# A change to a kernel

A Trainium2 kernel in Tile. Each change is traced through the code before it is run; then its result is given, and at the end why.

## The inputs

From the reference program:

~~~python
kernel_name = 'mk_conv_attn_hybrid_d2_conv_nchw256_c1d509'
~~~

The reference program's inputs, by name, type and shape:

~~~text
x: float32 [8, 256, 32, 32]
L0_conv_wq: float32 [4, 64, 64]
L0_conv_wk: float32 [4, 64, 64]
L0_conv_wv: float32 [4, 64, 64]
L0_conv_w_off_dw: float32 [64, 1, 6, 6]
L0_conv_b_off_dw: float32 [64]
L0_conv_w_off_pw: float32 [2, 64]
L0_conv_cpb_w1: float32 [64, 2]
L0_conv_cpb_b1: float32 [64]
L0_conv_cpb_w2: float32 [64, 64]
L0_conv_cpb_b2: float32 [64]
L0_conv_cpb_w3: float32 [1, 64]
L0_conv_cpb_b3: float32 [1]
L0_conv_w_out: float32 [256, 256]
L0_conv_b_out: float32 [256]
L1_attn_q_weight: float32 [256, 256]
L1_ffn_router_w: float32 [8, 256]
L1_ffn_w1: float32 [8, 256, 256]
L1_ffn_b1: float32 [8, 256]
L1_ffn_w2: float32 [8, 256, 256]
L1_ffn_b2: float32 [8, 256]
~~~

## The kernel

This version passes the check below. Parts that the changes do not touch are left out, as marked.

~~~python
from contextlib import ExitStack
import numpy as np
import concourse.bass as bass
import concourse.tile as tile
from concourse import mybir
from concourse._compat import with_exitstack
F32 = mybir.dt.float32
I32 = mybir.dt.int32
AF = mybir.ActivationFunctionType
ALU = mybir.AluOpType
AX = mybir.AxisListType
PSUM = bass.MemoryType.PSUM
P = 128
C = 256
H = W = 32
N = H * W
NJ = 64
KS = 6
E = 8
Q = 256
EPS = 1e-5
LARGE, SMALL = 256, 128
def tiles_of(slots):
    return (2 * N + E * (slots - 1)) // slots
TILES = tiles_of(SMALL) + 1
ROWS = max(tiles_of(LARGE) * LARGE, TILES * SMALL)
_PAR = [
    ("wq", 256), ("wk", 256), ("wv", 256), ("wo", 512), ("w2", 128), ("z3", 47),
    ("dw", 36), ("dwb", 1), ("pw", 4), ("w1x", 1), ("w1y", 1), ("cb1", 1), ("cb2", 1), ("cb3", 1),
    ("bo", 2), ("rw", 64),
]
_CST = [
    ("ident", 128), ("gavg", 128), ("base", 128), ("basef", 128),
    ("gq", 1), ("cx", 1), ("cy", 8), ("rev", 8),
    ("one", 1), ("before", 128), ("full", 8), ("upto", E * E), ("tiles", TILES), ("form", 12),
]
def _columns(spec):
    at, out = 0, {}
    for name, n in spec:
        out[name] = slice(at, at + n)
        at += n
    return out, at
PAR, NPAR = _columns(_PAR)
CST, NCST = _columns(_CST)
STEPS = 128
TURNS = STEPS // 2
def second_form(b, table, n):
    return n % 2 == 1
def in_order(tc, free):
    last, loose = {}, {}
    def after(ins, before):
        tc.add_manual_dep(
            ins, before.name,
            mybir.DependencyInfo(mybir.DependencyClass.NoSync, mybir.DependencyReason.DATA),
            reason="in order",
        )
    for ins in tc.nc.cur_bb.bb.instructions:
        before, others = last.get(ins.engine), loose.setdefault(ins.engine, [])
        if before is not None and (ins.name in free or not others):
            after(ins, before)
        if ins.name in free:
            others.append(ins)
        else:
            for other in others:
                after(ins, other)
            others.clear()
            last[ins.engine] = ins
@with_exitstack
def tile_conv_attn_hybrid(ctx: ExitStack, tc: tile.TileContext, x, par, qw, w1, w2_, cst, out):
    nc = tc.nc
    NB = x.shape[0]
    cpool = ctx.enter_context(tc.tile_pool(name="const", bufs=1))
    one = ctx.enter_context(tc.tile_pool(name="one", bufs=1))
    small = ctx.enter_context(tc.tile_pool(name="small", bufs=2))
    t8 = ctx.enter_context(tc.tile_pool(name="t8", bufs=7))
    t2 = ctx.enter_context(tc.tile_pool(name="t2", bufs=12))
    hpool = ctx.enter_context(tc.tile_pool(name="h", bufs=1))
    w1pool = ctx.enter_context(tc.tile_pool(name="w1", bufs=2))
    w2pool = ctx.enter_context(tc.tile_pool(name="w2", bufs=2))
    abpool = ctx.enter_context(tc.tile_pool(name="ab", bufs=2))
    dram = ctx.enter_context(tc.tile_pool(name="dram", bufs=3, space=bass.MemoryType.DRAM))
    ps_s = ctx.enter_context(tc.tile_pool(name="ps_s", bufs=1, space=PSUM))
    ps_h = ctx.enter_context(tc.tile_pool(name="ps_h", bufs=2, space=PSUM))
    ps_a = ctx.enter_context(tc.tile_pool(name="ps_a", bufs=1, space=PSUM))
    ps_m = ctx.enter_context(tc.tile_pool(name="ps_m", bufs=2, space=PSUM))
    def big(name):
        return t8.tile([P, 2, N], F32, tag="t8", name=name)
    def low(name, shape=(P, 2, Q)):
        return t2.tile(list(shape), F32, tag="t2", name=name)
    def psum(name):
        return ps_m.tile([P, 512], F32, tag="ps", name=name)
    def tokens(name):
        return big(name).rearrange("p a (m d) -> p (a m) d", d=C)
    still = ps_a.tile([P, 512], F32, tag="still", name="still")
# ... lines 95 to 99 left out
    def xin(b):
        return x[b].rearrange("(k p) h w -> p k (h w)", p=P)
    xb0 = big("xb")
    nc.sync.dma_start(out=xb0, in_=xin(0))
    cs = cpool.tile([P, NCST], F32, name="cs")
    nc.scalar.dma_start(out=cs, in_=cst)
    pr_ = cpool.tile([P, NPAR], F32, name="pr_")
    nc.scalar.dma_start(out=pr_, in_=par)
    qwt = cpool.tile([P, 2, C], F32, name="qwt")
    nc.sync.dma_start(out=qwt, in_=qw.rearrange("(k p) e -> p k e", p=P))
    def par_(name):
        return pr_[:, PAR[name]]
    def cst_(name):
        return cs[:, CST[name]]
    ident = cst_("ident")
    wq = par_("wq").rearrange("p (k o) -> p k o", k=2)
    wk = par_("wk").rearrange("p (k o) -> p k o", k=2)
    wv = par_("wv").rearrange("p (k o) -> p k o", k=2)
    wo = par_("wo").rearrange("p (k o) -> p k o", k=2)
    rw = par_("rw").rearrange("p (k e) -> p k e", k=2)
    base = cst_("base")
    rev = cst_("rev")
    pw = par_("pw")
    pwf = cpool.tile([P, 4, 32], F32, name="pwf")
    nc.vector.tensor_copy(pwf, pw.unsqueeze(2).to_broadcast([P, 4, 32]))
    frames = [cpool.tile([P, 36, 2, W + 2], F32, name=f"qp{n}") for n in range(2)]
    for qp in frames:
        nc.gpsimd.memset(qp, 0.0)
    c3s = [cpool.tile([P, 2, 2, 16], F32, name=f"c3{n}") for n in range(2)]
    for c3 in c3s:
        nc.gpsimd.memset(c3, 0.0)
    kvd = cpool.tile([P, 2, P], F32, name="kvd")
    nc.gpsimd.memset(kvd, 0.0)
    nw1y = cpool.tile([P, 1], F32, name="nw1y")
    nc.vector.tensor_scalar(nw1y, par_("w1y"), -1.0, None, ALU.mult)
    ncb2 = cpool.tile([P, 1], F32, name="ncb2")
    nc.vector.tensor_scalar(ncb2, par_("cb2"), -1.0, None, ALU.mult)
    lin_ = cpool.tile([P, 2], F32, name="lin_")
    lp = psum("lin")
    nc.tensor.matmul(lp[:, 0:1], lhsT=par_("w2"), rhs=par_("w1y"), start=True, stop=True)
    nc.vector.tensor_copy(lin_[:, 0:1], lp[:, 0:1])
    nc.vector.tensor_copy(lin_[:, 1:2], par_("cb2"))
    lp = psum("lin")
    nc.tensor.matmul(
        lp[:, 0:2], lhsT=par_("z3")[:, 15:16].to_broadcast([P, P]), rhs=lin_, start=True, stop=True
    )
    lin = cpool.tile([P, 2, 12], F32, name="lin")
    nc.vector.tensor_scalar(lin[:, 0], cst_("form"), lp[:, 0:1], None, ALU.mult)
    nc.vector.tensor_scalar(lin[:, 1], cst_("form"), lp[:, 1:2], par_("cb3"), ALU.mult, ALU.add)
    def inside(qp, k, h):
        return qp.rearrange("p (f r) k x -> p r f k x", f=4)[:, 4 * h : 4 * h + 4, :, k, 1 : W + 1]
    def halves(h):
        return slice(h * 512, (h + 1) * 512)
    def quarter(q):
        return slice(q * Q, (q + 1) * Q)
    def run(steps):
        for _ in steps:
            pass
    xss = [nc.dram_tensor(f"xs{n}", [ROWS, C], F32, kind="Internal").ap() for n in range(2)]
    power = cpool.tile([P, 8], F32, name="power")
    nc.vector.memset(power, -0.5)
    sents = set()
    zero = low("zero", (P, C))
    nc.vector.memset(zero, 0.0)
    run0, run1, run2 = (cpool.tile([P, 14, E], F32, name=f"run{n}") for n in range(3))
    for r in (run0, run1, run2):
        nc.vector.memset(r, 0.0)
    chosen = run0[:, 5:14]
    ends = cpool.tile([P, 9], F32, name="ends")
    nc.vector.memset(ends, 0.0)
    def prep(b, xb, st):
        qp = frames[b % 2]
        stats = small.tile([P, 2, 2, 6], F32, name="stats")
        mv = small.tile([P, 2, 2], F32, name="mv")
        gmean, dm = tiny[3][:, 0:2], tiny[3][:, 2:4]
        for k in range(2):
            for h in range(2):
                nc.vector.bn_stats(stats[:, k, h, :], xb[:, k, halves(h)])
            nc.vector.bn_aggr(mv[:, k, :], stats[:, k, :, :].rearrange("p h s -> p (h s)"))
            yield
        gm = psum("gm")
        nc.tensor.matmul(gm[:, 0:2], lhsT=cst_("gavg"), rhs=mv[:, :, 0], start=True, stop=True)
        nc.vector.tensor_copy(gmean, gm[:, 0:2])
        nc.vector.tensor_sub(dm, mv[:, :, 0], gm[:, 0:2])
        away = small.tile([P, 2], F32, name="away")
# ... lines 185 to 187 left out
        yield
        gv = psum("gv")
        nc.tensor.matmul(gv[:, 0:2], lhsT=cst_("gavg"), rhs=mv[:, :, 1], start=True, stop=True)
        grs = small.tile([P, 2], F32, name="grs")
        nc.vector.tensor_scalar(grs, gv[:, 0:2], EPS, None, ALU.add)
        yield
        nc.gpsimd.tensor_tensor(grs, grs, power[:, 0:2], ALU.pow)
        yield
        xn = xb
        for k in range(2):
            nc.vector.tensor_scalar(
                xn[:, k, :], xb[:, k, :], gmean[:, k : k + 1], grs[:, k : k + 1], ALU.subtract, ALU.mult
            )
            yield
        for k in range(2):
            for h in range(2):
                qs = psum("qs")
                nc.tensor.matmul(qs, lhsT=wq[:, k, :], rhs=xn[:, k, halves(h)], start=True, stop=True)
                nc.scalar.copy(inside(qp, k, h), qs.rearrange("p (r f x) -> p r f x", f=4, x=W))
            yield
        nonlocal convolving
# ... lines 209 to 221 left out
        oa = one.tile([P, 2, 8, 8], F32, name="oa")
# ... lines 223 to 237 left out
        gk = one.tile([P, 640], F32, name="gk")
# ... lines 239 to 248 left out
        ft = one.tile([P, 2 * NJ], F32, name="ft")
# ... lines 250 to 267 left out
        fd = dram.tile([2, NJ, P], F32, name="fd")
# ... lines 269 to 306 left out
        kv = psum("kv") if b else ps_h.tile([P, 2, 512], F32, tag="h2p", name="h2p")[:, 0, :]
# ... lines 308 to 329 left out
        kd = small.tile([P, 2, P], F32, name="kd")
        nc.vector.tensor_scalar(kd, kp[:, 0:256].rearrange("p (k j) -> p k j", k=2), 0.125, None, ALU.mult)
        vt = small.tile([P, 2, P], F32, name="vt")
# ... lines 333 to 337 left out
        st.update(kd=kd, vt=vt, qp=qp, c3=c3)
        yield
    def terms(b, k, h, part):
        number = 4 * k + 2 * h + part
        fd = sts[b]["fd"].rearrange("k (s r) f -> k r s f", r=2)
        ta = abpool.tile([P, 16, 2, 32], F32, name="ta")
        nb = abpool.tile([P, 16, 2, 16], F32, name="nb")
        nc_ = abpool.tile([P, 2, 8, 16], F32, name="nc")
# ... lines 346 to 352 left out
        def scale():
            nc.scalar.activation(taf, taf, AF.Identity, bias=par_("cb1"), scale=par_("w1x"))
            nc.scalar.activation(nbf, nbf, AF.Identity, scale=nw1y)
        def second():
            cps = [psum("cp") for _ in range(2)]
            for r, g in ((0, 0), (1, 1), (0, 1), (1, 0)):
                rs, gs = slice(64 * r, 64 * r + 64), slice(64 * g, 64 * g + 64)
                nc.tensor.matmul(
                    cps[r][gs, 0:128], lhsT=par_("w2")[rs, gs], rhs=nb[rs, 1::2, g, :],
                    start=True, stop=True, tile_position=(64 * r, 64 * g),
                )
            for r in range(2):
                nc.scalar.activation(
                    nc_[:, r].rearrange("p s y -> p (s y)"), cps[r][:, 0:128], AF.Identity, bias=ncb2,
                )
        def hold(half):
            nc.scalar.copy(held_nb[:, 4 * half : 4 * half + 4], nb[:, 8 * half + 1 : 8 * half + 8 : 2])
        return (ta, nb, nc_, b, number), scale, second, hold
    def first_layer(terms_, n):
        ta, nb, nc_, of, number = terms_
        h1 = hpool.tile([P, 2, 16, W], F32, name="h1", bufs=6)
        a = ta[:, n].unsqueeze(2).to_broadcast([P, 2, 16, W])
        b = nb[:, n].unsqueeze(3).to_broadcast([P, 2, 16, W])
        if second_form(of, number, n):
            b = held_nb[:, n // 2].unsqueeze(3).to_broadcast([P, 2, 16, W])
            nc.vector.tensor_tensor(h1, a, b, ALU.max)
            return h1, nc_[:, :, n // 2]
        nc.gpsimd.tensor_tensor(h1, a, b, ALU.subtract)
        return h1, None
    def rectify(h1, nc_):
        if nc_ is None:
            nc.scalar.activation(h1, h1, AF.Relu)
    def second_layer(h1, nc_):
        h2p = ps_h.tile([P, 2, 512], F32, tag="h2p", name="h2p")
# ... lines 387 to 392 left out
        h2 = hpool.tile([P, 2, 512], F32, name="h2", bufs=6)
# ... lines 394 to 401 left out
    def third_layer(st, k, h, part, h2s):
        if part == 0:
            st["sim"] = ps_s.tile([P, 512], F32, tag="sim", name="sim")
# ... lines 405 to 425 left out
    def softmax(st, k, h, ss, o, bank):
        ex = low("ex", (P, 4, 128))
        def each_head(src, op, name):
            part = small.tile([P, 32], F32, name=name + "p")
            nc.vector.tensor_reduce(part, src.rearrange("p c (j m) -> p (c j) m", m=16), AX.X, op)
            head = small.tile([P, 8], F32, name=name)
            nc.vector.tensor_reduce(
                head.rearrange("p (c g) -> p c g", g=2),
                part.rearrange("p (c q g) -> p c g q", q=4, g=2), AX.X, op,
            )
            return head
        def combine(src, head, op):
            for c in range(4):
                nc.vector.tensor_tensor(
                    ex[:, c].rearrange("p (q g m) -> p q g m", q=4, g=2),
                    src[:, c].rearrange("p (q g m) -> p q g m", q=4, g=2),
                    head[:, 2 * c : 2 * c + 2].unsqueeze(1).unsqueeze(3).to_broadcast([P, 4, 2, 16]), op,
                )
        def turn(src, name):
            tp = bank(name)
            for i in range(4):
                nc.tensor.transpose(tp[:, i * P : (i + 1) * P], src[:, i * P : (i + 1) * P], ident)
            return tp
# ... lines 449 to 457 left out
        at = low("at", (P, 512))
# ... lines 459 to 464 left out
    def statistics(src, mv):
        s6 = small.tile([P, 6], F32, name="ls6")
        nc.vector.bn_stats(s6, src)
        nc.vector.bn_aggr(mv, s6)
    def factors(mv, n):
        rs = small.tile([P, n], F32, name="lrs")
        nc.vector.tensor_scalar(rs, mv[:, :, 1], EPS, None, ALU.add)
        sh = small.tile([P, n], F32, name="lsh")
        nc.vector.tensor_scalar(sh, mv[:, :, 0], -1.0, None, ALU.mult)
        yield
        nc.gpsimd.tensor_tensor(rs, rs, power[:, 0:n], ALU.pow)
        nc.gpsimd.tensor_tensor(sh, sh, rs, ALU.mult)
        yield
        return rs, sh
    def normalize(src, dst, m0, by):
        rs, sh = by
        for m in range(rs.shape[1]):
            nc.scalar.activation(
                dst[:, m0 + m, :], src[:, m0 + m, :], AF.Identity, bias=sh[:, m : m + 1], scale=rs[:, m : m + 1]
            )
    def attention(b, st, o, rt):
        x = xres.pop(b)
        x1, tt, tn, qt = None, None, None, None
        def residual_bias(h):
            for k in range(2):
                xh = x[:, k, halves(h)]
                nc.scalar.activation(xh, xh, AF.Identity, bias=par_("bo")[:, k : k + 1])
        def to_query(h):
            nonlocal x1, tt, tn, qt
            if h == 0:
                x1 = tokens("x1")
            for pair in (2 * h, 2 * h + 1):
                wp = psum("wp").rearrange("p (u c) -> p u c", u=2)
                for u in range(2):
                    ts = slice((2 * pair + u) * P, (2 * pair + u + 1) * P)
                    for k in range(2):
                        nc.tensor.matmul(
                            wp[:, u, k * P : (k + 1) * P], lhsT=x[:, k, ts], rhs=ident, is_transpose=True,
                            start=(u == 0 and k == 0), stop=False, skip_group_check=True,
                        )
                    for k in range(2):
                        nc.tensor.matmul(
                            wp[:, u, :], lhsT=o[:, k, ts], rhs=wo[:, k, :],
                            start=False, stop=(k == 1), skip_group_check=True,
                        )
                nc.scalar.copy(x1[:, 2 * pair : 2 * pair + 2, :], wp)
            yield
            mv = tiny[2][:, 0:8].rearrange("p (u s) -> p u s", s=2)
            for u in range(4):
                if u == 2:
                    yield
                statistics(x1[:, 4 * h + u, :], mv[:, u, :])
            by = yield from factors(mv, 4)
            if h == 0:
                tt = tokens("tt")
            normalize(x1, tt, 4 * h, by)
            yield
            if h == 0:
                tn = big("tn")
            for k in range(2):
                tp = psum("bp")
                for m in range(4):
                    nc.tensor.transpose(
                        tp[:, m * P : (m + 1) * P], tt[:, 4 * h + m, k * P : (k + 1) * P], ident
                    )
                nc.scalar.copy(tn[:, k, halves(h)], tp)
            yield
            if h == 0:
                qt = big("qt")
            for e in range(2):
                qs = psum("q1")
                for k in range(2):
                    nc.tensor.matmul(
                        qs, lhsT=qwt[:, k, e * P : (e + 1) * P], rhs=tn[:, k, halves(h)],
                        start=(k == 0), stop=(k == 1),
                    )
                nc.scalar.copy(qt[:, e, halves(h)], qs)
            yield
        ut = lqs = None
        xu = dram.tile([N, C], F32, name="xu")
        uns = []
        def finish(q):
            mv = tiny[q % 2][:, 0:4].rearrange("p (u s) -> p u s", s=2)
            for u in range(2):
                statistics(x1[:, 2 * q + u, :], mv[:, u, :])
            by = yield from factors(mv, 2)
            normalize(x1, ut, 2 * q, by)
            yield
            tp = psum("bp").rearrange("p (k i) -> p k i", k=2)
            for k in range(2):
                for u in range(2):
                    nc.tensor.transpose(
                        tp[:, k, u * P : (u + 1) * P], ut[:, 2 * q + u, k * P : (k + 1) * P], ident
                    )
            un = low("un")
            nc.scalar.copy(un, tp)
            uns.append(un)
            yield
            pair = slice(2 * q, 2 * q + 2)
            nc.gpsimd.tensor_tensor(x1[:, pair, :], x1[:, pair, :], ut[:, pair, :], ALU.add)
            nc.sync.dma_start(out=xu.rearrange("(m p) c -> p m c", p=P)[:, pair, :], in_=x1[:, pair, :])
            if q % 2:
                lq = psum("lq")
                for k in range(2):
                    for p_ in (q - 1, q):
                        nc.tensor.matmul(
                            lq[32 * p_ : 32 * p_ + 32, 0:Q], lhsT=rw[:, k, :], rhs=uns[p_][:, k, :],
                            start=(k == 0), stop=(k == 1), tile_position=(0, 32 * p_),
                        )
                rows = slice(32 * q - 32, 32 * q + 32)
                nc.scalar.copy(lqs[rows], lq[rows, 0:Q])
                yield
        finishing = []
        def others():
            for f in list(finishing):
                if next(f, f) is f:
                    finishing.remove(f)
        def slots(todo, last):
            sgs = []
            for n in range(len(todo) + 1):
                if n < len(todo):
                    q, mp = todo[n]
                    ap = psum("ap").rearrange("p (u i) -> p u i", u=2)
                    for u in range(2):
                        m0 = (2 * mp + u) * P
                        for k in range(2):
                            nc.tensor.matmul(
                                ap[:, u, :], lhsT=tn[:, k, m0 : m0 + P], rhs=qt[:, k, quarter(q)],
                                start=(k == 0), stop=(k == 1),
                            )
                if n and n % 2 == 0:
                    q = todo[n - 1][0]
                    vp = psum("vp").rearrange("p (i c) -> p i c", i=2)
                    for s in range(2):
                        for u in range(2):
                            for i in range(2):
                                nc.tensor.matmul(
                                    vp[:, i, :], lhsT=sgs[s][:, u, i * P : (i + 1) * P],
                                    rhs=tt[:, 2 * todo[n - 2 + s][1] + u, :],
                                    start=(s == u == i == 0), stop=(s == u == 1), skip_group_check=True,
                                )
                    sgs.clear()
                if n < len(todo):
                    sg = low("sg")
                    nc.scalar.activation(sg, ap, AF.Sigmoid)
                    sgs.append(sg)
                if n and n % 2 == 0:
                    xs = x1[:, 2 * q : 2 * q + 2, :]
                    nc.vector.tensor_tensor(xs, xs, vp, ALU.add)
                    if last and (n == len(todo) or todo[n][0] != q):
                        finishing.append(finish(q))
                yield
        def upper():
            nonlocal attending
            residual_bias(0)
            yield
            yield from to_query(0)
            attending = True
            yield from slots([(q, mp) for q in range(2) for mp in range(2)], False)
            attending = False
        def rest():
            nonlocal attending, sorting, ut, lqs
            for n, _ in enumerate(softmax(st, 1, 1, st["last"], o, psum)):
                if n == 1:
                    residual_bias(1)
                yield
            yield from to_query(1)
            ut = tokens("ut")
            lqs = low("lqs", (P, Q))
            attending = True
            for n, _ in enumerate(slots([(q, mp) for q in range(4) for mp in range(2 if q < 2 else 0, 4)], True)):
                if n % 3 == 0:
                    yield
                    others()
                yield
                others()
            attending = False
            while finishing:
                yield
                others()
            attending = sorting = True
            steps = route(lqs, rt, LARGE if b == NB - 1 else SMALL)
            for _ in range(5):
                while b < NB - 1 and turn % 2 == 0:
                    yield
                next(steps)
                yield
            attending = sorting = False
            xs, group = xss[b % 2], f"slots{b}"
            for n in range(16):
                m, c = divmod(n, 2)
                sent = nc.gpsimd.indirect_dma_start(
                    out=xs[:, :], out_offset=bass.IndirectOffsetOnAxis(ap=rt["slot"][:, c, m : m + 1], axis=0),
                    in_=ut[:, m, :], in_offset=None,
                )
                if n:
                    tc.declare_no_dep(sent.ins, group=group, reason="other slots")
                tc.add_to_no_dep_group(group, sent.ins)
                sents.add(sent.ins.name)
                if n == 1:
                    run(steps)
                yield
            rt.update(xs=xs, xu=xu)
            mixtures.append((b, experts(b, rt)))
        return upper(), rest()
    def route(lqs, rt, slots_):
        def wide(a):
            return a.unsqueeze(2).to_broadcast([P, 8, E])
        def held(name, shape, dtype=F32):
            return small.tile(list(shape), dtype, name=name)
        revv = rev.unsqueeze(1).to_broadcast([P, 8, E])
        assert not convolving
        def part(n):
            return shared[:, 64 * n : 64 * n + 64].rearrange("p (m e) -> p m e", e=E)
        def few(n, size=8):
            return shared[:, 192 + n : 192 + n + size]
        bank = psum("lp")
        for c in range(2):
            nc.tensor.transpose(bank[:, c * P : (c + 1) * P], lqs[:, c * P : (c + 1) * P], ident)
        lg = part(0)
        nc.vector.tensor_copy(
# ... lines 686 to 688 left out
        def pick(name):
            m = one.tile([P, 8], F32, name="m" + name)
            nc.vector.tensor_reduce(m, lg, AX.X, ALU.max)
            eq, first = part(1), few(0)
            nc.vector.tensor_tensor(eq, lg, wide(m), ALU.is_equal)
            nc.vector.tensor_tensor(eq, eq, revv, ALU.mult)
            nc.vector.tensor_reduce(first, eq, AX.X, ALU.max)
            oh = one.tile([P, 8, E], F32, name="oh" + name)
            nc.vector.tensor_tensor(oh, wide(first), revv, ALU.is_equal)
            return m, oh
        m1, oh1 = pick("1")
        yield
        nc.vector.scalar_tensor_tensor(lg, oh1, -1e30, lg, ALU.mult, ALU.add)
        m2, oh2 = pick("2")
        nc.vector.tensor_tensor(chosen[:, 0:8], oh1, oh2, ALU.add)
        nc.vector.tensor_tensor(m1, m1, m2, ALU.subtract)
        yield
        ws = [held(f"weight{c}", (P, 8)) for c in range(2)]
        nc.scalar.activation(m1, m1, AF.Tanh, scale=0.5)
        sums = one.tile([P, 9, E], F32, name="sums")
        nc.vector.tensor_tensor(run1[:, 4:13], run0[:, 4:13], run0[:, 3:12], ALU.add)
        nc.vector.tensor_tensor(run2[:, 4:13], run1[:, 4:13], run1[:, 2:11], ALU.add)
        nc.vector.tensor_tensor(sums, run2[:, 4:13], run2[:, 0:9], ALU.add)
        yield
        cnt = psum("cnt")[:, 0:72].rearrange("p (m e) -> p m e", e=E)
        nc.tensor.matmul(cnt, lhsT=cst_("before"), rhs=chosen, start=True, stop=False, skip_group_check=True)
        nc.tensor.matmul(cnt, lhsT=cst_("one").to_broadcast([P, P]), rhs=sums, start=False, stop=True, skip_group_check=True)
        most = N // slots_
        need = shared[:, 64 : 64 + 8 * most].rearrange("p (e n) -> p e n", e=E)
        nc.vector.tensor_tensor(
            need, cnt[:, 8, :].unsqueeze(2).to_broadcast([P, E, most]),
            cst_("full")[:, :: slots_ // SMALL].unsqueeze(1).to_broadcast([P, E, most]), ALU.is_gt,
        )
        many = few(8)
        nc.vector.tensor_reduce(many, need, AX.X, ALU.add)
        nc.vector.tensor_tensor(
            part(1), many.unsqueeze(1).to_broadcast([P, E, E]), cst_("upto").rearrange("p (e f) -> p e f", e=E), ALU.mult
        )
        nc.vector.tensor_reduce(ends[:, 1:9], part(1), AX.X, ALU.add)
        at = part(2)
        nc.vector.scalar_tensor_tensor(
            at, ends[:, 0:8].unsqueeze(1).to_broadcast([P, 8, E]), float(slots_), cnt[:, 0:8, :], ALU.mult, ALU.add
        )
        yield
        for c in range(2):
            nc.vector.tensor_scalar(ws[c], m1, 0.5 - c, 0.5, ALU.mult, ALU.add)
        place = tiny[2][:, 0:8], tiny[3][:, 0:8]
        for c, oh in enumerate((oh1, oh2)):
            nc.vector.tensor_tensor(part(1), at, oh, ALU.mult)
            nc.vector.tensor_reduce(place[c], part(1), AX.X, ALU.add)
        slot = held("slot", (P, 2, 8), I32)
        for c in range(2):
            nc.vector.tensor_copy(slot[:, c], place[c])
        rt.update(slot=slot, w=ws)
        yield
        which = shared[:, 0 : TILES * (E - 1)].rearrange("p (t e) -> p t e", e=E - 1)
        nc.vector.tensor_tensor(
            which, ends[:, 1:8].unsqueeze(1).to_broadcast([P, TILES, E - 1]),
            cst_("tiles").unsqueeze(2).to_broadcast([P, TILES, E - 1]), ALU.is_le,
        )
        whose = shared[:, 168 : 168 + TILES]
        nc.vector.tensor_reduce(whose, which, AX.X, ALU.add)
        expert = held("expert", (P, TILES), I32)
        nc.vector.tensor_copy(expert, whose)
        rt.update(expert=expert)
    def experts(b, rt):
        xs = rt["xs"]
        slots_ = LARGE if b == NB - 1 else SMALL
        several = LARGE // slots_
        rounds = -(-tiles_of(slots_) // several)
        yv = dram.tile([rounds * LARGE, C], F32, name=f"ys{slots_}")
        rows, tokens_, first, second = {}, {}, {}, {}
        def at(t):
            return slice(t * LARGE, (t + 1) * LARGE)
        def fetch(t):
            rows[t] = low("xl")
            nc.sync.dma_start(out=rows[t], in_=xs[at(t), :].rearrange("(s p) c -> p s c", p=P))
        def weights(t, pool, width, w, name):
            f = pool.tile([P, 2, width], F32, name=name)
            for u in range(several):
                n = t * several + u
                e = nc.sync.value_load(rt["expert"][0:1, n : n + 1], min_val=0, max_val=E - 1)
                nc.sync.dma_start(out=f[:, u, :], in_=w[bass.ds(e, 1)].rearrange("e p c -> (e p) c"))
            return f
        fetch(0)
        fetch(1)
        first[0] = weights(0, w1pool, 2 * C + 2, w1, "w1")
        yield
        for n in range(rounds + 2):
            if n >= 2:
                f2, ht = second.pop(n - 2), tokens_.pop(n - 2)
                yp = psum("yp").rearrange("p (s c) -> p s c", s=2)
                for s in range(2):
                    for f in range(2):
                        nc.tensor.matmul(
                            yp[:, s, :], lhsT=ht[:, f, s * P : (s + 1) * P],
                            rhs=f2[:, s * several // 2, f * C : (f + 1) * C], start=(f == 0), stop=(f == 1),
                        )
                yt = low("yt")
                nc.vector.tensor_tensor(yt, yp, f2[:, 0:several, 2 * C :].to_broadcast([P, 2, C]), ALU.add)
                nc.sync.dma_start(out=yv[at(n - 2), :].rearrange("(s p) c -> p s c", p=P), in_=yt)
            if n == rounds + 1:
                break
            yield
            if n + 2 < rounds:
                fetch(n + 2)
            if n < rounds:
                second[n] = weights(n, w2pool, 3 * C, w2_, "w2")
            if 1 <= n <= rounds:
                f1, xg = first.pop(n - 1), tokens_[n - 1]
                hp = psum("hp").rearrange("p (f i) -> p f i", f=2)
                for f in range(2):
                    for u in range(several):
                        us = slice(u * slots_, (u + 1) * slots_)
                        for k in range(2):
                            nc.tensor.matmul(
                                hp[:, f, us], lhsT=f1[:, u, k * C + f * P : k * C + (f + 1) * P], rhs=xg[:, k, us],
                                start=(k == 0), stop=(k == 1),
                            )
                tokens_[n - 1] = ht = low("ht")
                for f in range(2):
                    for u in range(several):
                        us = slice(u * slots_, (u + 1) * slots_)
                        nc.scalar.activation(
                            ht[:, f, us], hp[:, f, us], AF.Gelu, bias=f1[:, u, 2 * C + f : 2 * C + f + 1]
                        )
            if n + 1 < rounds:
                first[n + 1] = weights(n + 1, w1pool, 2 * C + 2, w1, "w1")
            yield
            if n < rounds:
                xl = rows.pop(n)
                tp = psum("tp").rearrange("p (k i) -> p k i", k=2)
                for k in range(2):
                    for s in range(2):
                        nc.tensor.transpose(tp[:, k, s * P : (s + 1) * P], xl[:, s, k * P : (k + 1) * P], ident)
                tokens_[n] = xg = low("xg")
                nc.scalar.copy(xg, tp)
            yield
        sums.append((b, combine(b, rt, yv)))
    def combine(b, rt, yv):
        xu, slot = rt["xu"], rt["slot"]
        got, xc = {}, {}
        for n in range(22):
            if n >= 8 and n % 4 == 0:
                xl = xc.pop(n // 4 - 2)
                tp = psum("op").rearrange("p (k i) -> p k i", k=2)
                for k in range(2):
                    for u in range(2):
                        nc.tensor.transpose(tp[:, k, u * P : (u + 1) * P], xl[:, u, k * P : (k + 1) * P], ident)
                ot = low("ot")
                nc.scalar.copy(ot, tp)
                nc.sync.dma_start(
                    out=out[b].rearrange("(k p) h w -> p k (h w)", p=P)[:, :, quarter(n // 4 - 2)], in_=ot
                )
            if 3 <= n < 19:
                m, c = divmod(n - 3, 2)
                xl = xc[m // 2][:, m % 2, :]
                nc.vector.scalar_tensor_tensor(xl, got[m][:, c, :], rt["w"][c][:, m : m + 1], xl, ALU.mult, ALU.add)
            if n < 16:
                m, c = divmod(n, 2)
                if n % 4 == 0:
                    xc[m // 2] = low("xc")
                    nc.sync.dma_start(out=xc[m // 2], in_=xu.rearrange("(m p) c -> p m c", p=P)[:, m : m + 2, :])
                if c == 0:
                    got[m] = low("gs")
                nc.gpsimd.indirect_dma_start(
                    out=got[m][:, c, :], out_offset=None, in_=yv[:, :],
                    in_offset=bass.IndirectOffsetOnAxis(ap=slot[:, c, m : m + 1], axis=0),
                )
            yield
    class Side:
        def __init__(self, prep_steps):
            self.prep, self.waiting, self.busy, self.left = prep_steps, [], True, True
        def step(self, both=True):
            busy = False
            if self.waiting and not (sorting and self.busy):
                busy = self.busy
                self.busy = next(self.waiting[0], None)
                if self.busy is None:
                    self.waiting.pop(0)
                    self.busy = True
            if self.left and both and not busy:
                self.left = next(self.prep, self) is not self
        def finish(self):
            while self.left or self.waiting:
                self.step()
    sts, os_, xres = [{} for _ in range(NB)], {}, {}
# ... lines 876 to 891 left out
    mains, mixtures, sums = [], [], []
    def place(t):
        b, s = divmod(t, STEPS)
        return b, s // 64, s // 32 % 2
    def logits(t):
        b, k, h = place(t)
        ss = third_layer(sts[b], k, h, t // 4 % 8, h2s[:4])
        del h2s[:4]
        if ss is None:
            return None
        if (k, h) == (0, 0):
            os_[b] = big("o")
        if (k, h) == (1, 1):
            sts[b]["last"] = ss
        else:
            return softmax(sts[b], k, h, ss, os_[b], psum)
    def residual(b):
        xres[b] = big("x")
        nc.sync.dma_start(out=xres[b], in_=xin(b))
    def advance(what):
        for steps in list(what):
            if next(steps[1], what) is what:
                what.remove(steps)
    def mix(b, i, part):
        of = mixtures[0][0] if mixtures else NB
        odd, first_, last = (LATE, 2, 1) if b == NB - 1 else (ODD, 26, 9)
        if of == b - 2:
            if i in odd or part and (i == first_ or i - 1 in odd) or b == NB - 1 and i == odd[-1] + 2 and not part:
                step(mixtures)
        elif of == b - 3 and i == last and not part:
            step(mixtures)
    ODD = (31, 33, 35, 37, 39, 41, 43, 45, 47, 49, 51, 53, 55)
    LATE = (3, 7, 35, 37, 39, 41, 43, 45, 47, 49, 51, 53, 55)
    def step(what):
        if what and next(what[0][1], what) is what:
            what.pop(0)
    def whole():
        of = mixtures[0][0] if mixtures else NB
        for _ in range(3):
            if mixtures and mixtures[0][0] == of:
                step(mixtures)
    for n in range(NB * TURNS):
        b, i = divmod(n, TURNS)
        turn = i
        if i == 0:
            steps = iter(())
            if b + 1 < NB:
                xb = big("xb")
                nc.sync.dma_start(out=xb, in_=xin(b + 1))
                steps = prep(b + 1, xb, sts[b + 1])
            side = Side(steps)
        if b == 0 and i in (8, 16):
            nc.sync.dma_start(
                out=xss[i // 8 - 1].rearrange("(t p) c -> p t c", p=P),
                in_=zero.unsqueeze(1).to_broadcast([P, ROWS // P, C]),
            )
        if i == 46:
            residual(b)
        coming_ = (n // 8 + 1) * 16
        if coming_ < total and n % 8 == 0:
            b_, k_, h_ = place(coming_)
            coming, scale, second, hold = terms(b_, k_, h_, coming_ // 16 % 2)
        if n % 8 == 6 and coming_ < total:
            table = coming
        mix(b, i, 0)
        new = []
        if n + 2 < NB * TURNS:
            new = [first_layer(table, (2 * n + 4 + r) % 16) for r in range(2)]
        h1s += new
        h2s += [second_layer(*h1s.pop(0)) for _ in range(2)]
        for h in new:
            rectify(*h)
        ready = n % 2 == 0 and n and logits(2 * n - 1)
        if coming_ < total:
            if n % 8 == 3:
# ... lines 967 to 971 left out
            elif n % 8 == 6:
                hold(1)
        if i > 4 and not (sorting and i % 2):
            side.step(i > (8 if b else 4) and not (i > 44 and i % 8 in (3, 4)))
        if ready:
            side.waiting.append(ready)
        if i == 0 and b:
            mains.append((b, below))
        elif i == 53:
            above, below = attention(b, sts[b], os_.pop(b), {})
            mains.append((b, above))
        advance(mains)
        mix(b, i, 1)
        step(sums)
        if i == TURNS - 1:
            side.finish()
    logits(total - 1)
    mains.append((b, below))
    n = 0
    while mains:
        advance(mains)
        if sorting or n % 6 == 1 or not (attending or n % 3 != 1):
            whole()
        if sums and sums[0][0] < NB - 2:
            step(sums)
        n += 1
# ... lines 998 to 1004 left out
def _blocks(mats):
    a = np.zeros((P, len(mats) // 2, P), np.float32)
    for n, m in enumerate(mats):
        k, g = divmod(n, 2)
        a[g * 64 : (g + 1) * 64, k, g * 64 : (g + 1) * 64] = m
    return a.reshape(P, -1)
def _params(i):
    def twice(a):
        a = np.asarray(a).reshape(64, -1)
        return np.concatenate([a, a], 0)
    wide = np.zeros((P, 47), np.float32)
    pw = np.zeros((P, 2, 2), np.float32)
    for g in range(2):
        wide[g * 64 : (g + 1) * 64, 15 + 16 * g] = i["L0_conv_cpb_w3"][0]
        pw[g * 64 : (g + 1) * 64, g, :] = i["L0_conv_w_off_pw"].T
    w2 = i["L0_conv_cpb_w2"].T
    router = np.zeros((C, 32), np.float32)
    router[:, :E] = i["L1_ffn_router_w"].T
    cols = {
# ... lines 1024 to 1035 left out
        "cb2": twice(i["L0_conv_cpb_b2"]),
        "cb3": np.broadcast_to(i["L0_conv_cpb_b3"].reshape(1, 1), (P, 1)),
        "bo": i["L0_conv_b_out"].reshape(2, P).T,
        "rw": router.reshape(2, P, 32).transpose(1, 0, 2).reshape(P, 64),
    }
    return np.concatenate([cols[n] for n, _ in _PAR], 1)
def _constants():
    p = np.arange(P)
    j = np.arange(NJ)
    grid = np.stack([j % 8, j // 8])
    cols = {
        "ident": np.eye(P),
        "gavg": (p[:, None] // 8 == p[None, :] // 8) / 8.0,
        "base": np.broadcast_to(grid.reshape(1, 128), (P, 128)),
        "basef": np.tile(grid[(p // 32) % 2], (1, 2)),
        "gq": (2.0 * (p % 32) / 31.0 - 1.0)[:, None],
        "cx": (-0.5 - p % 32)[:, None],
        "cy": -0.5 - (4 * np.arange(8)[None, :] + p[:, None] // 32),
        "rev": np.broadcast_to(E - np.arange(E)[None, :], (P, E)),
        "one": np.ones((P, 1)),
        "before": p[:, None] < p[None, :],
        "full": np.broadcast_to(SMALL * np.arange(8.0)[None, :], (P, 8)),
        "upto": np.broadcast_to((np.arange(E)[None, :] <= np.arange(E)[:, None]).reshape(1, E * E), (P, E * E)),
        "tiles": np.broadcast_to(np.arange(TILES)[None, :], (P, TILES)),
        "form": np.array(
            [
                [second_form(b, 2 * kh + s // 16, s % 16) for b in range(3) for kh in range(4)]
                for s in 2 * (p % 16) + p // 64
            ]
        ),
    }
    return np.concatenate([cols[n].astype(np.float32) for n, _ in _CST], 1)
def arrays_of(inputs):
    i = {k: np.asarray(v) for k, v in inputs.items()}
    def rows(a):
        return a.reshape(E, 2, P, C).transpose(0, 2, 1, 3).reshape(E, P, 2 * C)
    b1 = i["L1_ffn_b1"].reshape(E, 2, P).transpose(0, 2, 1)
    return {
        "in_x": i["x"], "in_par": _params(i), "in_qw": i["L1_attn_q_weight"],
        "in_w1": np.concatenate([rows(i["L1_ffn_w1"]), b1], 2),
        "in_w2": np.concatenate([rows(i["L1_ffn_w2"]), np.broadcast_to(i["L1_ffn_b2"][:, None], (E, P, C))], 2),
        "in_cst": _constants(),
    }
def kernel(**inputs):
    import concourse.bacc as bacc
    from concourse.bass_utils import run_bass_kernel_spmd
    arrays = {k: np.ascontiguousarray(v) for k, v in arrays_of(inputs).items()}
    nc = bacc.Bacc("TRN2", target_bir_lowering=False, num_devices=1)
    args = [
        nc.dram_tensor(name, a.shape, mybir.dt.from_np(a.dtype), kind="ExternalInput").ap()
        for name, a in arrays.items()
    ]
    out = nc.dram_tensor("out_x", arrays["in_x"].shape, F32, kind="ExternalOutput").ap()
# ... lines 1089 to 1093 left out
~~~

## The check

Each version is built for the chip and then run in the instruction-level simulator with its race detector on. The run must end, and the outputs must be finite and agree with the reference within bounds. A version can fail by a data race, a semaphore race, a deadlock, NaN or inf, wrong values, a read of memory that it has not written, or a refusal by the build. The simulator fills memory that was never written with NaN and refuses most reads of bytes that still belong to an earlier tile. Tile gives a tile its slot at its first write; tiles of one tag take their slots in the order in which the code first writes them, while other ready work may be reordered; a deadlock over slots is found when the kernel is built. The race detector takes semaphore waits and drains, with what follows from them, as order. Queue order serves between TensorE's matmuls and transposes, except in the row-tile case below; on another engine it does not order a compute instruction's write after an earlier compute instruction's read, whatever the distance. It also counts as data races, when nothing orders them, two engines on one PSUM bank and 32-partition quadrant, reads included; two matmuls from different row tiles of one tiling mode into one bank and quadrant; and two Pool instructions in which different Q7 cores both read or both write the same 16 partitions, the cores being counted from each operand's start partition. A wait on an engine's compute instruction covers its earlier compute instructions. Most reads of SBUF or PSUM bytes last written under another tensor's name are refused, padding included.

## Change 1, to the kernel above

~~~diff
--- before.py
+++ after.py
@@ -32,7 +32,7 @@
 _CST = [
     ("ident", 128), ("gavg", 128), ("base", 128), ("basef", 128),
     ("gq", 1), ("cx", 1), ("cy", 8), ("rev", 8),
-    ("one", 1), ("before", 128), ("full", 8), ("upto", E * E), ("tiles", TILES), ("form", 12),
+    ("one", 1), ("before", 128), ("full", 8), ("upto", E * E), ("tiles", TILES), ("form", 12), ("token", 2 * N // P + tiles_of(LARGE) * LARGE // P),
 ]
 def _columns(spec):
     at, out = 0, {}
@@ -156,6 +156,10 @@
         for _ in steps:
             pass
     xss = [nc.dram_tensor(f"xs{n}", [ROWS, C], F32, kind="Internal").ap() for n in range(2)]
+    last_tiles = tiles_of(LARGE)
+    xsl = nc.dram_tensor("xsl", [last_tiles * LARGE, C + 1], F32, kind="Internal").ap()
+    zs = nc.dram_tensor("zs", [2 * N + last_tiles * LARGE, C], F32, kind="Internal").ap()
+    ids = cpool.tile([P, last_tiles, 2], I32, name="ids")
     power = cpool.tile([P, 8], F32, name="power")
     nc.vector.memset(power, -0.5)
     sents = set()
@@ -548,7 +552,7 @@
             for u in range(2):
                 statistics(x1[:, 2 * q + u, :], mv[:, u, :])
             by = yield from factors(mv, 2)
-            normalize(x1, ut, 2 * q, by)
+            normalize(x1, ut[:, :, 0:C], 2 * q, by)
             yield
             tp = psum("bp").rearrange("p (k i) -> p k i", k=2)
             for k in range(2):
@@ -561,7 +565,7 @@
             uns.append(un)
             yield
             pair = slice(2 * q, 2 * q + 2)
-            nc.gpsimd.tensor_tensor(x1[:, pair, :], x1[:, pair, :], ut[:, pair, :], ALU.add)
+            nc.gpsimd.tensor_tensor(x1[:, pair, :], x1[:, pair, :], ut[:, pair, 0:C], ALU.add)
             nc.sync.dma_start(out=xu.rearrange("(m p) c -> p m c", p=P)[:, pair, :], in_=x1[:, pair, :])
             if q % 2:
                 lq = psum("lq")
@@ -629,7 +633,11 @@
                     residual_bias(1)
                 yield
             yield from to_query(1)
-            ut = tokens("ut")
+            if b == NB - 1:
+                ut = t8.tile([P, 8, C + 1], F32, tag="t8", name="ut")
+                nc.vector.tensor_copy(ut[:, :, C], cst_("token")[:, 0:8])
+            else:
+                ut = tokens("ut")
             lqs = low("lqs", (P, Q))
             attending = True
             for n, _ in enumerate(slots([(q, mp) for q in range(4) for mp in range(2 if q < 2 else 0, 4)], True)):
@@ -650,9 +658,13 @@
                 next(steps)
                 yield
             attending = sorting = False
-            xs, group = xss[b % 2], f"slots{b}"
+            xs, group = xsl if b == NB - 1 else xss[b % 2], f"slots{b}"
             for n in range(16):
                 m, c = divmod(n, 2)
+                if b == NB - 1:
+                    c, m = divmod(n, 8)
+                    if n == 8:
+                        nc.vector.tensor_scalar(ut[:, :, C], ut[:, :, C], float(N), None, ALU.add)
                 sent = nc.gpsimd.indirect_dma_start(
                     out=xs[:, :], out_offset=bass.IndirectOffsetOnAxis(ap=rt["slot"][:, c, m : m + 1], axis=0),
                     in_=ut[:, m, :], in_offset=None,
@@ -756,12 +768,12 @@
         slots_ = LARGE if b == NB - 1 else SMALL
         several = LARGE // slots_
         rounds = -(-tiles_of(slots_) // several)
-        yv = dram.tile([rounds * LARGE, C], F32, name=f"ys{slots_}")
+        yv = None if b == NB - 1 else dram.tile([rounds * LARGE, C], F32, name=f"ys{slots_}")
         rows, tokens_, first, second = {}, {}, {}, {}
         def at(t):
             return slice(t * LARGE, (t + 1) * LARGE)
         def fetch(t):
-            rows[t] = low("xl")
+            rows[t] = low("xl", (P, 2, xs.shape[1]))
             nc.sync.dma_start(out=rows[t], in_=xs[at(t), :].rearrange("(s p) c -> p s c", p=P))
         def weights(t, pool, width, w, name):
             f = pool.tile([P, 2, width], F32, name=name)
@@ -786,7 +798,16 @@
                         )
                 yt = low("yt")
                 nc.vector.tensor_tensor(yt, yp, f2[:, 0:several, 2 * C :].to_broadcast([P, 2, C]), ALU.add)
-                nc.sync.dma_start(out=yv[at(n - 2), :].rearrange("(s p) c -> p s c", p=P), in_=yt)
+                if b < NB - 1:
+                    nc.sync.dma_start(out=yv[at(n - 2), :].rearrange("(s p) c -> p s c", p=P), in_=yt)
+                for s in range(2 if b == NB - 1 else 0):
+                    sent = nc.gpsimd.indirect_dma_start(
+                        out=zs[:, :], out_offset=bass.IndirectOffsetOnAxis(ap=ids[:, n - 2, s : s + 1], axis=0),
+                        in_=yt[:, s, :], in_offset=None,
+                    )
+                    if n > 2 or s:
+                        tc.declare_no_dep(sent.ins, group="results", reason="other tokens")
+                    tc.add_to_no_dep_group("results", sent.ins)
             if n == rounds + 1:
                 break
             yield
@@ -821,10 +842,36 @@
                 for k in range(2):
                     for s in range(2):
                         nc.tensor.transpose(tp[:, k, s * P : (s + 1) * P], xl[:, s, k * P : (k + 1) * P], ident)
+                if b == NB - 1:
+                    nc.vector.tensor_copy(ids[:, n], xl[:, :, C])
                 tokens_[n] = xg = low("xg")
                 nc.scalar.copy(xg, tp)
             yield
-        sums.append((b, combine(b, rt, yv)))
+        sums.append((b, combine(b, rt, yv) if b < NB - 1 else add_up(b, rt)))
+    def add_up(b, rt):
+        xu, got = rt["xu"].rearrange("(m p) c -> p m c", p=P), []
+        zv = zs[0 : 2 * N, :].rearrange("(c m p) d -> p c m d", c=2, p=P)
+        for q in range(4):
+            pair = slice(2 * q, 2 * q + 2)
+            xl, z0, z1 = low("xc"), low("z0"), low("z1")
+            nc.sync.dma_start(out=xl, in_=xu[:, pair, :])
+            nc.sync.dma_start(out=z0, in_=zv[:, 0, pair, :])
+            nc.scalar.dma_start(out=z1, in_=zv[:, 1, pair, :])
+            got.append((xl, z0, z1))
+        for q, (xl, *zc) in enumerate(got):
+            tp = psum("op").rearrange("p (k i) -> p k i", k=2)
+            for u in range(2):
+                for c in range(2):
+                    nc.vector.scalar_tensor_tensor(
+                        xl[:, u, :], zc[c][:, u, :], rt["w"][c][:, 2 * q + u : 2 * q + u + 1], xl[:, u, :],
+                        ALU.mult, ALU.add,
+                    )
+                for k in range(2):
+                    nc.tensor.transpose(tp[:, k, u * P : (u + 1) * P], xl[:, u, k * P : (k + 1) * P], ident)
+            ot = low("ot")
+            nc.scalar.copy(ot, tp)
+            nc.sync.dma_start(out=out[b].rearrange("(k p) h w -> p k (h w)", p=P)[:, :, quarter(q)], in_=ot)
+        yield
     def combine(b, rt, yv):
         xu, slot = rt["xu"], rt["slot"]
         got, xc = {}, {}
@@ -945,6 +992,12 @@
                 out=xss[i // 8 - 1].rearrange("(t p) c -> p t c", p=P),
                 in_=zero.unsqueeze(1).to_broadcast([P, ROWS // P, C]),
             )
+        if b == 0 and i == 24:
+            rows_ = xsl.rearrange("(t p) c -> p t c", p=P)
+            nc.sync.dma_start(
+                out=rows_[:, :, 0:C], in_=zero.unsqueeze(1).to_broadcast([P, last_tiles * LARGE // P, C])
+            )
+            nc.sync.dma_start(out=rows_[:, :, C], in_=cst_("token")[:, 2 * N // P :])
         if i == 46:
             residual(b)
         coming_ = (n // 8 + 1) * 16
@@ -1057,6 +1110,7 @@
         "full": np.broadcast_to(SMALL * np.arange(8.0)[None, :], (P, 8)),
         "upto": np.broadcast_to((np.arange(E)[None, :] <= np.arange(E)[:, None]).reshape(1, E * E), (P, E * E)),
         "tiles": np.broadcast_to(np.arange(TILES)[None, :], (P, TILES)),
+        "token": P * np.arange(_CST[-1][1])[None, :] + p[:, None],
         "form": np.array(
             [
                 [second_form(b, 2 * kh + s // 16, s % 16) for b in range(3) for kh in range(4)]
~~~

### Trace

1. Hunks in order.
- `_CST` gains `token`. `tiles_of(LARGE)` = 4088 // 256 = 15, so its width is 16 + 30 = 46 columns.
- New DRAM `xsl` [3840, 257] and `zs` [5888, 256], and SBUF `ids` [P, 15, 2] I32.
- `finish` slices `ut` to `0:C`.
- The last batch's `ut` is [P, 8, 257] in tag `t8`, with column C set from `token`.
- The last batch scatters to `xsl`, choice by choice, with `+N` on column C at n = 8.
- `experts` widens `xl`, drops `yv` for the last batch, scatters `yt` into `zs` by `ids`, and copies `ids` out of `xl`.
- `add_up` replaces `combine` for the last batch, using `t2` and `ps`.
- At b = 0, i = 24, `xsl` is filled with zeros and pad tokens.
- `_constants` gets `token`.

2. Constant values. `P * np.arange(_CST[-1][1])[None, :] + p[:, None]` has 46 columns because `token` is the last entry. Column t on partition p holds 128t + p. Columns 0..7 are token numbers 0..1023. Columns 16..45 are 2048..5887, inside the 5888 rows of `zs`. All are exact in fp32.

3. Does SBUF still fit? Printed allocations, rounded to 32 B per partition:
- `t8` 7 × 8192 = 57344; `t2` 12 × 2048 = 24576; `h` 49152; `ab` 14336; `w1` 8256; `w2` 12288.
- `const` 34656, from cs 3072, pr_ 6272, qwt 2048, pwf 512, frames 19584, c3s 512, kvd 1024 and small ones.
- `one` 4448; `small` about 5760.

The sum is about 210816. Growth is `t8` 7 × 32 = 224, `t2` 12 × 32 = 384 (2056 rounds to 2080), cs 192 and ids 128: 928 in all. That gives about 211744 against about 208 KiB. The definitions of `tiny`, `shared` and `held_nb` are left out. Their uses total 24 + 208 + 256 = 488 columns, and every printed user is Vector, Scalar or Tensor, never Pool, which is consistent with the PSUM tile `still` of 512 columns. That placement is unseen, so a margin of about 1 KiB remains with some doubt.

4. Initial fill of `xsl`. `rows_[:, :, 0:C]` takes `zero.unsqueeze(1)` broadcast to [P, 30, 256]; `rows_[:, :, C]` is [P, 30] from the 30 token columns. Row 128t + p receives 2048 + 128t + p. The second DMA is one 4-byte descriptor per element: 3840 / 16 = 240 per engine, far under the 65,535 that the Trainium skill gives as the HWDGE limit. Together they write all 257 columns. `zero` now lives to i = 24 instead of 16, holding one of 12 `t2` slots. Softmax tiles begin at i = 16 and take the others, and the DMA needs nothing from them.

5. Does the early write of `ut` deadlock tag `t8`? The `tensor_copy` now comes before the slots loop, so the slot is taken earlier. Live in the last batch are x, o, x1, tt, tn, qt; with `ut` that is seven, and `bufs=7`. No next `xb` exists when `b + 1 < NB` is false. Even if an older tile must be released first, its readers precede this write in program order, so no cycle forms.

6. Scatter into `xsl`. `in_=ut[:, m, :]` is 257 wide and the `xs` rows are 257. Columns 0..255 come from `normalize(x1, ut[:, :, 0:C], ...)`, which writes all eight m over q = 0..3; column 256 comes from the copy. For n = 0..7, c = 0; at n = 8 Vector adds 1024 in place; n = 8..15 use c = 1. Could the add overtake scatters 0..7 that read column C? Group `slots{b}` holds only scatters, so the Vector write keeps its write-after-read dependency on their completion, and scatters 8..15 keep their read-after-write on it. Vector waits on scatters 0..7, which read `slot` and `ut`; nothing in them waits for later Vector work. Scatter 0 declares no exemption and therefore waits on both fill DMAs.

7. Does the split of `route` still supply offsets? Five `next` calls reach the yield after `rt.update(slot=slot, w=ws)`, so all sixteen columns exist; `run(steps)` at n = 1 is unchanged.

8. `experts`, b = NB-1. `several` = 1 and `rounds` = 15. Trip n = 0 copies `xl[:, :, C]` [P, 2] into `ids[:, 0]`; n = 14 writes the last, `ids[:, 14]`. The results for tile 0 go out at n = 2 and for tile 14 at n = 16, with `ids[:, n - 2]` written two trips before. Row order agrees: `xl` uses `(s p)`, `ht` slices by s, and `yt[:, s, :]` goes with `ids[:, n-2, s]`. The fp32-to-int32 copy is SBUF to SBUF on Vector. Offsets and source are SBUF and the destination is DRAM, on Pool, as the Trainium skill requires for indirect DMA.

9. Are the `zs` destinations unique and complete? The skill's DMA page warns about repeated indices in one scatter. Each occupied row carries c·1024 + token, used once. An empty row keeps its own 2048 + r. Hence each DMA has distinct rows, the 30 scatters are mutually disjoint, and rows 0..2047 are all written exactly once. The exemption in group `results` is therefore true to memory; the readers in `add_up` lie outside it and keep their dependencies on the scatters.

10. `add_up`. `zv` reads row c·1024 + m·128 + p, matching the token numbering and `rt["w"][c][:, m]`, with m = 2q + u. Slots: `xc`, `z0`, `z1` for four q take exactly 12 `t2` slots, then `ot` is a thirteenth. For q = 0, four multiply-adds and four transposes run before `ot` is written, and they free `z0`, `z1` and `xl` without needing `ot`. Earlier holders include `yt` and the previous `combine`, which `step(what)` exhausts first because it advances only `what[0]`. `tp` goes through the two `ps` slots, each released by its copy. Activation's `z1` DMAs precede its `ot` copies and for their data and slots wait only on scatters and old slots, so no loop is likely.

11. Operands: each `scalar_tensor_tensor` has SBUF inputs starting at partition 0 and an exact in-place output. Transposes read 128-column slices only. Each output quarter is written once. For other batches `ut[:, :, 0:C]` is the whole width and `xs.shape[1]` is 256, so nothing changes. The final driving lines (998 to 1004) are left out; `add_up` is still a generator, with one yield.

12. Weighing. No certain fault is found. Remaining doubts, in order: SBUF room with unseen allocations, and the builder's treatment of the element-strided fill. The riskiest new access is the read of `zs`, never initialised; it is closed by the token stamp and by the dependencies that the readers in `add_up` keep on the scatters, since `tc.declare_no_dep(sent.ins, group="results", reason="other tokens")` exempts scatters only from one another. The forecast is a pass.

Verdict before the run: it passes the check (chance of passing: 82 in 100).

### Result

The version passed the check.

## Why change 1 passed

A near version failed with a data race:

~~~text
RaceCondition: Single-core race (core 0)
WRITE(zs) without proper synchronization with prior op WRITE(zs) that updates DMASW2_49 to 464, but this WRITE only waited on DMASW2_49 >= 448. Both are SDMA packets (numbered per (queue, engine) ring, over the whole run, in the order their producers registered them): prior is packets on SWDGE queue 0 (qPoolDynamic) engines 10,11,12,13,14,15 (#226 on engine 0); current is packets on SWDGE queue 0 (qPoolDynamic) engines 0,1,2,3,4,5,6,7,8,9,10,11,12,13,14,15 (#227 on engine 0): the two DMAs spray these bytes over their engines differently (or the simulator does not know which engine moves which  [cut]
[cut]
~~~

From that version to this one (the hunks that bear on the fault; one other is left out):

~~~diff
--- before.py
+++ after.py
@@ -33,5 +33,5 @@
     ("ident", 128), ("gavg", 128), ("base", 128), ("basef", 128),
     ("gq", 1), ("cx", 1), ("cy", 8), ("rev", 8),
-    ("one", 1), ("before", 128), ("full", 8), ("upto", E * E), ("tiles", TILES), ("form", 12), ("token", 8),
+    ("one", 1), ("before", 128), ("full", 8), ("upto", E * E), ("tiles", TILES), ("form", 12), ("token", 2 * N // P + tiles_of(LARGE) * LARGE // P),
 ]
 def _columns(spec):
@@ -159,12 +159,11 @@
     last_tiles = tiles_of(LARGE)
     xsl = nc.dram_tensor("xsl", [last_tiles * LARGE, C + 1], F32, kind="Internal").ap()
-    zs = nc.dram_tensor("zs", [2 * N + 1, C], F32, kind="Internal").ap()
+    zs = nc.dram_tensor("zs", [2 * N + last_tiles * LARGE, C], F32, kind="Internal").ap()
     ids = cpool.tile([P, last_tiles, 2], I32, name="ids")
     power = cpool.tile([P, 8], F32, name="power")
     nc.vector.memset(power, -0.5)
     sents = set()
-    zero = low("zero", (P, C + 1))
-    nc.vector.memset(zero[:, 0:C], 0.0)
-    nc.vector.memset(zero[:, C : C + 1], float(2 * N))
+    zero = low("zero", (P, C))
+    nc.vector.memset(zero, 0.0)
     run0, run1, run2 = (cpool.tile([P, 14, E], F32, name=f"run{n}") for n in range(3))
     for r in (run0, run1, run2):
@@ -992,11 +991,12 @@
             nc.sync.dma_start(
                 out=xss[i // 8 - 1].rearrange("(t p) c -> p t c", p=P),
-                in_=zero[:, 0:C].unsqueeze(1).to_broadcast([P, ROWS // P, C]),
+                in_=zero.unsqueeze(1).to_broadcast([P, ROWS // P, C]),
             )
         if b == 0 and i == 24:
+            rows_ = xsl.rearrange("(t p) c -> p t c", p=P)
             nc.sync.dma_start(
-                out=xsl.rearrange("(t p) c -> p t c", p=P),
-                in_=zero.unsqueeze(1).to_broadcast([P, last_tiles * LARGE // P, C + 1]),
+                out=rows_[:, :, 0:C], in_=zero.unsqueeze(1).to_broadcast([P, last_tiles * LARGE // P, C])
             )
+            nc.sync.dma_start(out=rows_[:, :, C], in_=cst_("token")[:, 2 * N // P :])
         if i == 46:
             residual(b)
@@ -1111,5 +1111,5 @@
         "upto": np.broadcast_to((np.arange(E)[None, :] <= np.arange(E)[:, None]).reshape(1, E * E), (P, E * E)),
         "tiles": np.broadcast_to(np.arange(TILES)[None, :], (P, TILES)),
-        "token": P * np.arange(8)[None, :] + p[:, None],
+        "token": P * np.arange(_CST[-1][1])[None, :] + p[:, None],
         "form": np.array(
             [
~~~

Every scatter into `zs` after the first carries `tc.declare_no_dep(sent.ins, group="results", reason="other tokens")`, so no dependency on their shared destination orders one after another. That is safe only if no row of `zs` is written by two of them. Occupied rows of `xsl` carry a distinct c·1024 + token. Empty rows are the weak place: the fill `nc.sync.dma_start(out=rows_[:, :, C], in_=cst_("token")[:, 2 * N // P :])` gives row r the number 2048 + r, and `zs` has `2 * N + last_tiles * LARGE` = 5888 rows, so each empty row has its own spare row.

The near version filled column C of every row with `float(2 * N)` and gave `zs` one spare row, 2048. At most 2048 of the 3840 rows are occupied, so at least 1792 empty rows all scattered to that row, across several exempted DMAs. Its message reports this: WRITE(zs) against a prior WRITE(zs), the later one having waited only for `DMASW2_49 >= 448` where the prior raises it to 464. The message as shown, which is cut, does not print the row; row 2048 is the likely one, since it is the only row that the code lets two scatters share. The ordering rule comes from the message and from the Trainium skill's DMA page: two DMAs on one queue are not ordered without the completion semaphore.

On a chip. No chip run of this version is shown, and a pass in the simulator leaves that open.

The trace in hindsight. Step 9 decided it: own spare row per empty row, disjoint scatters, readers outside the group; step 4 supplies the stamp.

On a recount of step 3, `h1` is 2 × 16 × 32 × 4 B = 4096 B and `h2` 4096 B, six each, so "`h` 49152" stands; its sums of the printed allocations also stand, and "Growth is `t8` 7 × 32 = 224" takes 8 × 257 × 4 = 8224 against 8192, which holds.

Step 3 guessed at the placement of `tiny`, `shared` and `held_nb`; step 11 rested on the left-out driving lines. The pass settles both doubts of step 12 for the build and simulator: room, and the element-strided fill.

To carry over. When scatters are exempted from ordering among themselves, check that padding rows too have destinations that no other exempted scatter writes; one shared spare row is a write-write race even if nobody reads it.
